# Shorter path for the last edge block: full-precision repeat of its hidden sums, with reordered pipeline steps on two engines

A Trainium2 kernel in raw Bass, reviewed for correctness before it was run.

## The reference

~~~python
import numpy as np
import jax
import jax.numpy as jnp
def _softmax(x, axis=-1):
    return jax.nn.softmax(x, axis=axis)
def _gelu(x):
    return jax.nn.gelu(x, approximate=True)
def _silu(x):
    return jax.nn.silu(x)
def _sigmoid(x):
    return jax.nn.sigmoid(x)
def _layernorm(x, axis=-1, eps=1e-05):
    m = jnp.mean(x, axis=axis, keepdims=True)
    v = jnp.var(x, axis=axis, keepdims=True)
    return (x - m) / jnp.sqrt(v + eps)
def _scatter_add(tgt, idx, src, axis=0):
    return tgt.at[idx].add(src)
def _segment_sum(src, seg, n):
    return jax.ops.segment_sum(src, seg, n)
kernel_name = 'mk_gnn_resnorm_d1_gnn_r32_1c1727'
def setup_inputs(seed: int=0):
    np.random.seed(seed)
    _w = jnp.asarray
    def _rec_inputs():
        import jax
        import jax.numpy as jnp
        _gk = jax.random.key(seed)
        x = -0.001812 + 1 * jax.random.normal(jax.random.fold_in(_gk, 1), (3125, 32), jnp.float32)
        _s = jax.random.randint(jax.random.fold_in(_gk, 2), (25000,), 0, 3125, jnp.int32)
        _d = jax.random.randint(jax.random.fold_in(_gk, 3), (25000,), 0, 3125, jnp.int32)
        _loop = jnp.arange(3125, dtype=jnp.int32)
        src = jnp.concatenate([_s, _d, _loop])
        dst = jnp.concatenate([_d, _s, _loop])
        _o = jnp.argsort(dst, stable=True)
        src = src[_o]
        dst = dst[_o]
        edge_attr_10 = jax.random.uniform(jax.random.fold_in(_gk, 12), (53125, 10), jnp.float32, 0.0, 0.999998)
        edge_attr_3 = 0.00158508 + 0.999651 * jax.random.normal(jax.random.fold_in(_gk, 13), (53125, 3), jnp.float32)
        edge_weight = jax.random.uniform(jax.random.fold_in(_gk, 14), (53125,), jnp.float32, 0.0, 0.999997)
        return (x, src, dst, edge_attr_10, edge_attr_3, edge_weight)
    x, src, dst, edge_attr_10, edge_attr_3, edge_weight = _rec_inputs()
    def _L0_gnn_setup():
        import jax, jax.numpy as jnp
        import numpy as np
        SQRT3 = 3.0 ** 0.5
        def _mlp(emb, w1, w2):
            h = jax.nn.relu(emb @ w1 / jnp.sqrt(jnp.float32(w1.shape[0])))
            return h @ w2 / jnp.sqrt(jnp.float32(w2.shape[0]))
        key = jax.random.key(seed)
        ks = jax.random.split(key, 10)
        N, E = (10000, 5000)
        x = jax.random.normal(ks[0], (N, 32), jnp.float32)
        edge_src = jax.random.randint(ks[1], (E,), 0, N)
        edge_dst = jax.random.randint(ks[2], (E,), 0, N)
        edge_vec = jax.random.normal(ks[3], (E, 3), jnp.float32)
        emb = jax.random.uniform(ks[4], (E, 10), jnp.float32)
        norm = jax.random.uniform(ks[5], (E,), jnp.float32)
        fc1_w1 = jax.random.normal(ks[6], (10, 16), jnp.float32)
        fc1_w2 = jax.random.normal(ks[7], (16, 512), jnp.float32)
        fc2_w1 = jax.random.normal(ks[8], (10, 16), jnp.float32)
        fc2_w2 = jax.random.normal(ks[9], (16, 384), jnp.float32)
        return dict(x=x, edge_src=edge_src, edge_dst=edge_dst, edge_vec=edge_vec, emb=emb, norm=norm, num_nodes=N, fc1_w1=fc1_w1, fc1_w2=fc1_w2, fc2_w1=fc2_w1, fc2_w2=fc2_w2)
    _L0_gnn_all = _L0_gnn_setup()
    _L0_gnn_in = {k: v for k, v in _L0_gnn_all.items() if k in ('fc1_w1', 'fc1_w2', 'fc2_w1', 'fc2_w2')}
    del _L0_gnn_all
    return {'x': x, 'src': src, 'dst': dst, 'edge_attr_10': edge_attr_10, 'edge_attr_3': edge_attr_3, 'edge_weight': edge_weight, 'L0_gnn_fc1_w1': _L0_gnn_in['fc1_w1'], 'L0_gnn_fc1_w2': _L0_gnn_in['fc1_w2'], 'L0_gnn_fc2_w1': _L0_gnn_in['fc2_w1'], 'L0_gnn_fc2_w2': _L0_gnn_in['fc2_w2']}
def reference(x, src, dst, edge_attr_10, edge_attr_3, edge_weight, L0_gnn_fc1_w1, L0_gnn_fc1_w2, L0_gnn_fc2_w1, L0_gnn_fc2_w2):
    import jax
    import jax.numpy as jnp
    def _L0_gnn_ref(x, edge_src, edge_dst, edge_vec, emb, norm, num_nodes, fc1_w1, fc1_w2, fc2_w1, fc2_w2):
        import jax, jax.numpy as jnp
        import numpy as np
        SQRT3 = 3.0 ** 0.5
        def _mlp(emb, w1, w2):
            h = jax.nn.relu(emb @ w1 / jnp.sqrt(jnp.float32(w1.shape[0])))
            return h @ w2 / jnp.sqrt(jnp.float32(w2.shape[0]))
        E = edge_vec.shape[0]
        r = edge_vec / jnp.linalg.norm(edge_vec, axis=1, keepdims=True)
        sh1 = SQRT3 * r
        xs, xd = (x[edge_src], x[edge_dst])
        s1 = jnp.concatenate([xs[:, :8], xd[:, :8]], axis=1)
        v1 = jnp.concatenate([xs[:, 8:].reshape(E, 8, 3), xd[:, 8:].reshape(E, 8, 3)], axis=1)
        w = _mlp(emb, fc1_w1, fc1_w2)
        Wss = w[:, 0:128].reshape(E, 16, 8)
        Wvv = w[:, 128:256].reshape(E, 16, 8)
        Wsv = w[:, 256:384].reshape(E, 16, 8)
        Wvs = w[:, 384:512].reshape(E, 16, 8)
        a1 = 1.0 / jnp.sqrt(32.0)
        vdot1 = jnp.einsum('euk,ek->eu', v1, sh1) / SQRT3
        s_t = a1 * (jnp.einsum('eu,euw->ew', s1, Wss) + jnp.einsum('eu,euw->ew', vdot1, Wvv))
        v_t = a1 * (jnp.einsum('eu,euw->ew', s1, Wsv)[:, :, None] * sh1[:, None, :] + jnp.einsum('euk,euw->ewk', v1, Wvs))
        w2 = _mlp(emb, fc2_w1, fc2_w2)
        Ass = w2[:, 0:64].reshape(E, 8, 8)
        Avv = w2[:, 64:128].reshape(E, 8, 8)
        Bss = w2[:, 128:192].reshape(E, 8, 8)
        Bvv = w2[:, 192:256].reshape(E, 8, 8)
        Csv = w2[:, 256:320].reshape(E, 8, 8)
        Cvs = w2[:, 320:384].reshape(E, 8, 8)
        a2 = 1.0 / jnp.sqrt(16.0)
        vdot2 = jnp.einsum('euk,ek->eu', v_t, sh1) / SQRT3
        scal = a2 * (jnp.einsum('eu,euw->ew', s_t, Ass) + jnp.einsum('eu,euw->ew', vdot2, Avv))
        gates = a2 * (jnp.einsum('eu,euw->ew', s_t, Bss) + jnp.einsum('eu,euw->ew', vdot2, Bvv))
        vecs = a2 * (jnp.einsum('eu,euw->ew', s_t, Csv)[:, :, None] * sh1[:, None, :] + jnp.einsum('euk,euw->ewk', v_t, Cvs))
        edge_out = jnp.concatenate([jnp.tanh(scal), (vecs * jnp.tanh(gates)[:, :, None]).reshape(E, 24)], axis=1)
        edge_out = edge_out * norm[:, None]
        return jax.ops.segment_sum(edge_out, edge_dst, num_segments=num_nodes)
    x = _layernorm(x + _L0_gnn_ref(x, src, dst, edge_attr_3, edge_attr_10, edge_weight, 3125, L0_gnn_fc1_w1, L0_gnn_fc1_w2, L0_gnn_fc2_w1, L0_gnn_fc2_w2), axis=-1)
    return x
_drawn_inputs = setup_inputs
def setup_inputs(seed=0):
    import zlib
    import numpy as np
    out = dict(_drawn_inputs(seed))
    spreads = {}
    factors = {}
    for name, (base, spread) in spreads.items():
        noise = np.random.default_rng([zlib.crc32(name.encode()), seed]).standard_normal(out[name].shape)
        drawn = base * np.exp(spread * noise) if base else spread * noise
        out[name] = jnp.asarray(drawn.astype(out[name].dtype))
    for name, factor in factors.items():
        out[name] = (out[name] * factor).astype(out[name].dtype)
    return out
~~~

## The kernel before

This version passed the check below.

Parts that the change does not touch are left out, as marked.

~~~python
import math
from contextlib import ExitStack
import concourse.bass as bass
from concourse import mybir
F32 = mybir.dt.float32
BF16 = mybir.dt.bfloat16
I32 = mybir.dt.int32
ALU = mybir.AluOpType
ACT = mybir.ActivationFunctionType
AX = mybir.AxisListType
N = 3125
E = 53125
D = 32
TE = 128
T = 4
BE = TE * T
NB = -(-E // BE)
EP = NB * BE
TILES = NB * T
WIN = 42
PARTS = 3
OH = 10
P = 125
NT = N // P
OC = 40
HID = 10
SB = 12
SUPERS = -(-NB // SB)
CHUNK = 32 * NT
CA = 16
CB = 4
KP = 5
TA = CA * T
HALVES = ((0, 13), (13, NT))
FIRST = 8
STRIPES = ((0, 112), (112, P))
SQRT3 = math.sqrt(3.0)
EPS = 1e-5
def program(nc, xp, xt, src_t, dst_t, dst_rows, base_col, bases_row, emb, vec_t, wgt, w1, w2a, w2b, out):
    ctx = ExitStack()
    with ctx:
        def sb(name, shape, dt=F32):
            return ctx.enter_context(nc.sbuf_tensor(name, shape, dt))
        def sem(name):
            return ctx.enter_context(nc.semaphore(name))
# ... lines 46 to 50 left out
        iota = sb("iota", [128, P])
        rank_i = sb("rank_i", [KP, WIN, PARTS], I32)
        rank = sb("rank", [KP, WIN, PARTS])
        rank_c = sb("rank_c", [KP, WIN, PARTS])
        rank_high = sb("rank_high", [KP, WIN, PARTS], BF16)
        spread_s = sb("spread_s", [KP, WIN, PARTS])
        spread = sb("spread", [KP, WIN, PARTS], BF16)
        strip_sum = sb("strip_sum", [128, D])
        sel_w = sb("sel_w", [128, 8])
        sel_g = sb("sel_g", [128, 4, 8])
        of_group = sb("of_group", [128, 4])
        of_part = sb("of_part", [128, 4])
        sum_m = sb("sum_m", [128, 4, 8])
        rep_m = sb("rep_m", [128, 4, 16, 8], BF16)
        less = [sb(f"less{n}", [128, 128], BF16) for n in range(2)]
        w_first = sb("w_first", [96, 2, 128], BF16)
        w_f = sb("w_f", [128, 128])
        w_z = sb("w_z", [128, 2, D])
        no_rows = sb("no_rows", [WIN, PARTS, D], BF16)
        place_r = [sb(f"place{n}", [KP, CB * BE], BF16) for n in range(3)]
        src_i = sb("src_i", [128, TILES], I32)
        dst_i = sb("dst_i", [128, TILES], I32)
        dst_f = sb("dst_f", [128, TILES])
        base_i = sb("base_i", [NB, 1], I32)
        base_f = sb("base_f", [NB, 1])
# ... lines 76 to 78 left out
        ext = sb("ext", [128, 1])
        misfits = sb("misfits", [1, 1], I32)
        e_dram = nc.dram_tensor("e_dram", (PARTS, NB * HID, BE), BF16, kind="Internal").ap()
        x_dram = nc.dram_tensor("x_dram", (N + WIN, PARTS, D), BF16, kind="Internal").ap()
        place_dram = nc.dram_tensor("place_dram", (KP, NB * BE), BF16, kind="Internal").ap()
# ... lines 84 to 88 left out
        e_in = sb("e_in", [SB * HID, BE])
        e_rest = sb("e_rest", [SB * HID, BE])
        e_part = sb("e_part", [SB * HID, PARTS, BE], BF16)
        fe_r = [sb(f"fe{n}", [128, T, 4, 32]) for n in range(2)]
        along_r = [sb(f"along{n}", [128, T, 3, 16]) for n in range(2)]
        f_r = [sb(f"f{n}", [128, BE]) for n in range(2)]
        h1_r = [sb(f"h1_{n}", [128, BE]) for n in range(2)]
        h2_r = [sb(f"h2_{n}", [128, BE]) for n in range(3)]
        p_s = sb("p_s", [128, 4, BE])
        z_s = sb("z_s", [128, 4, BE])
        u_r = [sb(f"u{n}", [128, BE]) for n in range(2)]
        v_s = sb("v_s", [128, BE], BF16)
        m1 = sb("m1", [128, T, 4, 16])
        m2 = sb("m2", [128, T, 2, 16])
        gsc = sb("gsc", [128, T, 16])
        m4 = sb("m4", [128, T, 3, 8])
        m5_r = [sb(f"m5_{n}", [128, T, 3, 8]) for n in range(2)]
        acc = sb("acc", [128, 4 * CHUNK])
        eo_all = sb("eo_all", [128, NB, T, OC])
        late = eo_all[:].rearrange("p b t c -> p (b t c)")
        at = [20 * T * OC]
        def early(rows, size):
            first = at[0]
            at[0] += size
            assert at[0] <= NB * T * OC
# ... lines 114 to 139 left out
        ps = ctx.enter_context(nc.psum_tensor("ps", [128, 8, 512], F32))
        f_ps = ps[:, 4, :]
        s2_ps = ps[:, 5, :]
        h1_ps = ps[:, 5, :]
        rows_ps = ps[:, 4, 0:T * D].rearrange("p (t d) -> p t d", t=T)
        h2_ps = ps[:, 6, :]
        v_ps = ps[:, 7, :]
        node_bank = {NB - 3: 4, NB - 2: 5}
        oht_ps = ps[0:WIN * PARTS, 6, :]
        ohs_ps = ps[:, 4, T * D:T * D + T * WIN].rearrange("p (t m) -> p t m", t=T)
        turned_ps = ps[:, 7, :]
        last_ps = ps[:, 0, :]
        src_loaded = sem("src_loaded")
        xt_loaded = sem("xt_loaded")
# ... lines 154 to 159 left out
        place_step = sem("place_step")
        spread_ready = sem("spread_ready")
        bases_loaded = sem("bases_loaded")
        weights_loaded = sem("weights_loaded")
        wgt_loaded = sem("wgt_loaded")
        nodes_loaded = sem("nodes_loaded")
        pool_consts = sem("pool_consts")
        zeroed = sem("zeroed")
        acc_zeroed = sem("acc_zeroed")
        setup_step = sem("setup_step")
        consts_ready = sem("consts_ready")
        rep_step = sem("rep_step")
        misfit_parts = sem("misfit_parts")
        misfit_sum = sem("misfit_sum")
        misfits_ready = sem("misfits_ready")
        warm_set = sem("warm_set")
        n2_ready = sem("n2_ready")
        r4_step = sem("r4_step")
        norm_ready = sem("norm_ready")
        x_part_ready = sem("x_part_ready")
        x_rest_ready = sem("x_rest_ready")
        x_stored = sem("x_stored")
        weights_ready = sem("weights_ready")
        place_ready = sem("place_ready")
        r4_ready = sem("r4_ready")
# ... lines 185 to 209 left out
        p_done = sem("p_done")
        s1_step = sem("s1_step")
        v_step = sem("v_step")
        rep_done = sem("rep_done")
        z_done = sem("z_done")
        s2_done = sem("s2_done")
        u_ready = sem("u_ready")
# ... lines 217 to 243 left out
        STEPS = range(-5, NB + 1)
# ... lines 245 to 436 left out
        def _(act):
# ... lines 438 to 445 left out
            def copy_f(m):
                act.wait_ge(f_turned, m + 1)
                if m >= 2:
                    act.wait_ge(g_done, m - 1)
                nc.scalar.copy(f_r[m % 2][:], f_ps).then_inc(f_copied, 1)
            def copy_u(k):
                act.wait_ge(s2_done, k + 1)
                if k >= 2:
                    act.wait_ge(tr_done, k - 1)
                nc.scalar.copy(u_r[k % 2][:], s2_ps).then_inc(u_ready, 1)
            def copy_sources(m):
                act.wait_ge(gathered[m % 4], 16 * T * (m // 4 + 1))
# ... lines 458 to 474 left out
            def part_of_v(m, n):
                act.wait_ge(s1_step, 3 * m + n + 1)
                nc.scalar.copy(v_s[:], v_ps).then_inc(v_step, 1)
            def hidden_1(m):
                act.wait_ge(h1_done, m + 1)
# ... lines 480 to 482 left out
            def hidden_2(m):
                act.wait_ge(h2_done, m + 1)
                if m >= 3:
                    act.wait_ge(z_done, m - 2)
                nc.scalar.activation(h2_r[m % 3][:], h2_ps, ACT.Relu, scale=1.0 / math.sqrt(10.0)).then_inc(h2_ready, 1)
            def part_of_emb(q, n):
# ... lines 489 to 493 left out
                else:
                    act.wait_ge(e_rest_ready, q + 1)
                nc.scalar.copy(e_part[0:rows, n, :], (e_in if n == 0 else e_rest)[0:rows]).then_inc(e_part_ready, 1)
            def later_emb(i):
                if i >= 3 and i % SB == 3 and i // SB + 1 < SUPERS:
                    part_of_emb(i // SB + 1, 0)
                if i >= 4 and i % SB == 4 and i // SB + 1 < SUPERS:
                    part_of_emb(i // SB + 1, 1)
            def part_of_x(n):
                if n == 0:
                    act.wait_ge(xt_loaded, 32)
                else:
                    act.wait_ge(x_rest_ready, n)
                nc.scalar.copy(x_part[:, :, n, :], xt_s if n == 0 else x_rest).then_inc(x_part_ready, 1)
            act.dma_start(dst_row_i, dst_rows).then_inc(dst_rows_loaded, 16)
            act.dma_start(base_i[:], base_col).then_inc(dst_rows_loaded, 16)
# ... lines 510 to 513 left out
            act.wait_ge(place_ready, 1)
            nc.scalar.copy(place_part[:, 0, :], place_f).then_inc(place_step, 1)
            act.wait_ge(place_ready, 2)
            nc.scalar.copy(place_part[:, 1, :], place_sq).then_inc(place_step, 1)
            part_of_x(1)
            part_of_emb(0, 0)
            part_of_x(2)
            part_of_emb(0, 1)
            act.wait_ge(n2_ready, 1)
            nc.scalar.activation(nrm_t[:, 0:TA], n2_t[:, 0:TA], ACT.Sqrt).then_inc(norm_ready, 1)
            act.wait_ge(e_part_ready, PARTS)
            act.dma_start(e_dram[:, 0:SB * HID, :].rearrange("n r e -> r n e"), e_part[0:SB * HID]).then_inc(e_stored, 16)
            copy_oht(0)
            act.wait_ge(emb_zeroed, 1)
            act.wait_ge(e_stored, 16)
            for first in (0, 32, 64):
                act.dma_start(emb_r[0][first:first + PARTS * HID], e_dram[:, 0:HID, :]).then_inc(emb_loaded[0], 16)
            for i in STEPS:
                if real(i):
                    hidden_2(i)
                if real(i):
                    part_of_v(i, 0)
                if real(i + 1):
                    hidden_1(i + 1)
                if real(i):
                    part_of_v(i, 1)
                if i == -1:
                    act.wait_ge(n2_ready, 2)
                    nc.scalar.activation(nrm_t[:, TA:TILES], n2_t[:, TA:TILES], ACT.Sqrt).then_inc(norm_ready, 1)
                if real(i + 3) and i < 2:
                    copy_sources(i + 3)
                if real(i + 3):
                    copy_rows(i + 3)
                if real(i + 3) and i >= 2:
                    copy_sources(i + 3)
                if real(i + 4):
                    copy_one_hot(i + 4)
                if real(i + 4) and i + 4 >= 1:
                    copy_oht(i + 4)
                if real(i):
                    part_of_v(i, 2)
                if real(i - 3):
                    tanhs(i - 3)
                if real(i - 1):
                    copy_u(i - 1)
                if real(i + 2):
                    copy_f(i + 2)
                later_emb(i)
            tanhs(NB - 2)
            tanhs(NB - 1)
            nc.scalar.activation(warmed[:], warm[:], ACT.Sqrt)
            for n, (first, end) in enumerate(HALVES):
# ... lines 566 to 575 left out
        def _(dve):
# ... lines 577 to 607 left out
            for n in range(3):
                last = nc.vector.memset(emb_r[n][:], 0.0)
            last.then_inc(emb_zeroed, 1)
            dve.wait_ge(pool_consts, 5)
            link(nc.vector.tensor_copy(rank[:], rank_i[:]))
# ... lines 613 to 617 left out
            link(nc.vector.tensor_copy(place_f, dst_row_i))
            link(nc.vector.tensor_scalar(place_f, place_f, base_f[:], None, ALU.subtract))
            nc.vector.engine_nop().then_inc(place_ready, 1)
            nc.vector.tensor_tensor(place_sq, place_f, place_f, ALU.mult).then_inc(place_ready, 1)
            rest_of_x(0)
            link(nc.vector.tensor_scalar(bad, place_f, float(WIN), None, ALU.is_ge))
            dve.wait_ge(place_step, 3)
            nc.vector.tensor_tensor(place_part[:, 2, :], place_sq, place_part[:, 1, :], ALU.subtract).then_inc(place_step, 1)
# ... lines 626 to 631 left out
            dve.wait_ge(misfit_sum, 1)
            nc.vector.tensor_copy(misfits[:], ps[0:1, 7, 0:1]).then_inc(misfits_ready, 1)
            link(nc.vector.tensor_tensor(rank_c[:], rank_c[:], rank_high[:], ALU.subtract))
            link(nc.vector.tensor_scalar(spread_s[:], rank[:], ident[0:KP, 0:1], 2.0, ALU.mult, ALU.mult))
            for row in (1, 2):
                link(nc.vector.tensor_scalar(spread_s[:], spread_s[:], ident[0:KP, row:row + 1], None, ALU.subtract))
            link(nc.vector.scalar_tensor_tensor(out=spread_s[:], in0=rank_high[:], scalar=ident[0:KP, 3:4], in1=spread_s[:],
                                                op0=ALU.mult, op1=ALU.add))
# ... lines 640 to 649 left out
            link(nc.vector.tensor_copy(w1_mid, w1_s))
            nc.vector.tensor_copy(w_first[32:64], w1_mid[32:64]).then_inc(weights_ready, 1)
            nc.vector.tensor_tensor(w_first[64:96], w1_s[64:96], w1_mid[64:96], ALU.subtract).then_inc(weights_ready, 1)
            link(nc.vector.tensor_scalar(w_f[:], w2a_s[:, 1, :], c1 * SQRT3, None, ALU.mult))
            nc.vector.scalar_tensor_tensor(out=w_f[:], in0=w2a_s[:, 0, :], scalar=c1, in1=w_f[:], op0=ALU.mult,
                                           op1=ALU.add).then_inc(weights_ready, 1)
            link(nc.vector.tensor_reduce(sel_w[:], ident[:].rearrange("p (j c) -> p c j", j=16), AX.X, ALU.add))
            link(nc.vector.memset(sum_m[:, 3:4, :], 0.0))
            nc.vector.tensor_copy(sum_m[:, 0:3, :], sel_w[:].unsqueeze(1).to_broadcast([128, 3, 8])).then_inc(consts_ready, 1)
            link(nc.vector.tensor_reduce(of_group[:], ident[:].rearrange("p (g c) -> p g c", g=4), AX.X, ALU.add))
            link(nc.vector.tensor_reduce(of_part[:], ident[:].rearrange("p (g n c) -> p n g c", g=4, n=4), AX.XY, ALU.add))
            nc.vector.tensor_scalar(less[1][:], ident[:], of_part[:, 2:3], -1.0, ALU.mult, ALU.mult).then_inc(rep_step, 1)
            link(nc.vector.tensor_tensor(of_part[:, 0:1], of_part[:, 0:1], of_part[:, 1:2], ALU.add))
            link(nc.vector.tensor_tensor(of_part[:, 1:2], of_part[:, 1:2], of_part[:, 2:3], ALU.add))
            link(nc.vector.tensor_tensor(of_part[:, 0:1], of_part[:, 0:1], of_part[:, 2:3], ALU.add))
            nc.vector.tensor_scalar(less[0][:], ident[:], of_part[:, 1:2], -1.0, ALU.mult, ALU.mult).then_inc(rep_step, 1)
            for g in range(4):
                link(nc.vector.tensor_scalar(sel_g[:, g, :], sel_w[:], of_group[:, g:g + 1], of_part[:, 0:1], ALU.mult, ALU.mult))
                nc.vector.tensor_copy(rep_m[:, g], sel_g[:, g, :].unsqueeze(1).to_broadcast([128, 16, 8])).then_inc(rep_step, 1)
            def late_constants():
                dve.wait_ge(weights_loaded, 48)
                link(nc.vector.tensor_scalar(w_z[:], w_z[:], c2, None, ALU.mult))
                nc.vector.tensor_scalar(w_z[:, 0, 16:24], w_z[:, 0, 16:24], SQRT3, None, ALU.mult).then_inc(weights_ready, 1)
                nc.vector.tensor_copy(iota[:], iota_i[:]).then_inc(consts_ready, 1)
                dve.wait_ge(dst_loaded, 16)
                nc.vector.tensor_copy(dst_f[:], dst_i[:]).then_inc(place_ready, 1)
                nc.vector.memset(acc[:], 0.0).then_inc(acc_zeroed, 1)
                link(nc.vector.tensor_reduce(strip_sum[:], ident[:].rearrange("p (g c) -> p c g", g=4), AX.X, ALU.add))
                nc.vector.tensor_scalar(centre[:], strip_sum[:], -1.0 / D, None, ALU.add).then_inc(consts_ready, 1)
            def products(m):
                dve.wait_ge(g_done, m + 1)
                dve.wait_ge(h1_ready, m + 1)
                nc.vector.tensor_tensor(p_s[:], ps[:, 0:4, :], h1_r[m % 2][:].unsqueeze(1).to_broadcast([128, 4, BE]),
                                        ALU.mult).then_inc(p_done, 1)
            def base_of(k):
                if k == 0:
                    dve.wait_ge(bases_loaded, 16)
                return dve.value_load(bases[0:1, k:k + 1], min_val=0, max_val=N - 1)
            def accumulate(k, base):
                dve.wait_ge(node_done, k + 1)
                if k == 0:
                    dve.wait_ge(acc_zeroed, 1)
                if k >= NB - 3:
                    dve.wait_ge(acc_done, k)
                nodes = acc[:, bass.ds(base, WIN)]
                nc.vector.tensor_tensor(nodes, nodes, ps[:, node_bank.get(k, 6), 0:WIN], ALU.add).then_inc(acc_done, 1)
            def gated(k):
                gates = eo_all[:, k, :, 0:16]
                dve.wait_ge(tanh_done, k + 1)
                if k == 0:
                    dve.wait_ge(wgt_loaded, 16)
                nc.vector.tensor_tensor(gates, gates, wgt_s[:, T * k:T * k + T].unsqueeze(2).to_broadcast([128, T, 16]),
                                        ALU.mult).then_inc(weighed, 1)
            def outputs(k):
                dve.wait_ge(weighed, k + 1)
                nc.vector.tensor_tensor(eo_all[:, k, :, 16:OC].rearrange("p t (u k) -> p t k u", k=3), m5_r[k % 2][:],
                                        eo_all[:, k, :, 0:8].unsqueeze(2).to_broadcast([128, T, 3, 8]),
                                        ALU.mult).then_inc(eo_done, 1)
            def sum_along(m):
                dve.wait_ge(directed, m + 1)
                nc.vector.tensor_reduce(fe_r[m % 2][:, :, 0, 16:32], along_r[m % 2][:].rearrange("p t k u -> p t u k"), AX.X, ALU.add
                                        ).then_inc(along_done, 1)
            def products2(k):
                dve.wait_ge(rep_done, k + 1)
                dve.wait_ge(h2_ready, k + 1)
                nc.vector.tensor_tensor(z_s[:], ps[:, 0:4, :], h2_r[k % 3][:].unsqueeze(1).to_broadcast([128, 4, BE]),
                                        ALU.mult).then_inc(z_done, 1)
            def gates(k):
                dve.wait_ge(tr_done, k + 1)
                if k == 0:
# ... lines 720 to 722 left out
                e_ps = (last_ps if k == NB - 1 else turned_ps).rearrange("p (t g c) -> p t g c", t=T, g=4)
                r = r4[:, T * k:T * k + T, 1:4].unsqueeze(3).to_broadcast([128, T, 3, 8])
                nc.vector.tensor_tensor(m4[:], e_ps[:, :, 0:1, 16:24].to_broadcast([128, T, 3, 8]), r,
                                        ALU.mult).then_inc(vec_step, 1)
                r = r4[:, T * k:T * k + T, :].unsqueeze(3).to_broadcast([128, T, 4, 16])
                nc.vector.tensor_tensor(m1[:], e_ps[:, :, :, 0:16], r, ALU.mult).then_inc(fin_step, 1)
                dve.wait_ge(vec_step, k + 1)
# ... lines 730 to 735 left out
            for i in STEPS[:-1]:
                if real(i):
                    products(i)
                if real(i - 3):
                    gates(i - 3)
                if real(i - 1):
                    products2(i - 1)
                if real(i - 5):
                    base = base_of(i - 5)
                if real(i - 4):
                    gated(i - 4)
                if real(i - 5):
                    accumulate(i - 5, base)
                if real(i - 3):
                    gate_sums(i - 3)
                if real(i - 4):
                    outputs(i - 4)
                if real(i + 2):
                    sum_along(i + 2)
                if i == 0:
                    late_constants()
                for step, at_step in enumerate((-2, -2, 0, 0, 0, 1, 1, 1)):
                    if i == at_step:
                        if step >= 1 and step != 2:
                            dve.wait_ge(r4_step, step if step < 2 else step - 1)
                        ins = directions(step, TA, TILES)
                        if step == 1:
                            ins.then_inc(n2_ready, 1)
                        elif step == 7:
                            ins.then_inc(r4_ready, 1)
                        else:
                            ins.then_inc(r4_step, 1)
            o, a, b, c, d = range(NB - 5, NB)
            flag = dve.value_load(misfits[0:1, 0:1], min_val=0, max_val=EP)
            bases_of = {k: base_of(k) for k in (o, a, b)}
            gated(a)
            outputs(a)
            gates(b)
            products2(d)
            gate_sums(b)
            gates(c)
            gated(b)
            gate_sums(c)
            outputs(b)
            accumulate(o, bases_of[o])
            bases_of.update((k, base_of(k)) for k in (c, d))
            gates(d)
            dve.wait_ge(tanh_done, NB - 1)
            gate_sums(d)
            accumulate(a, bases_of[a])
            gated(c)
            outputs(c)
            accumulate(b, bases_of[b])
            gated(d)
            outputs(d)
            accumulate(c, bases_of[c])
            accumulate(d, bases_of[d])
            with dve.If(flag):
                dve.wait_ge(acc_done, NB)
                dve.wait_ge(place_ready, 3)
                nc.vector.memset(acc[:], 0.0).then_inc(fb_step, 1)
                dve.wait_ge(fb_step, 1)
                with dve.Fori(0, NB) as i:
# ... lines 799 to 803 left out
                    with dve.Fori(0, NT) as m:
                        nc.vector.tensor_tensor(oh_w, iota[:].unsqueeze(1).to_broadcast([128, T, P]),
                                                dst_w[:].unsqueeze(2).to_broadcast([128, T, P]), ALU.is_equal).then_inc(fb_oh, 1)
                        dve.wait_ge(fb_oh, i * NT + m + 1)
                        nc.vector.tensor_scalar(dst_w[:], dst_w[:], -float(P), None, ALU.add).then_inc(fb_step, 1)
                        dve.wait_ge(fb_mm, i * NT + m + 1)
                        nodes = acc[0:D, bass.ds(m * P, P)]
                        nc.vector.tensor_tensor(nodes, nodes, ps[0:D, 0, 0:P], ALU.add).then_inc(fb_step, 1)
                        dve.wait_ge(fb_step, i * (2 + 2 * NT) + m * 2 + 5)
                nc.vector.engine_nop().then_inc(sums_ready, 1)
# ... lines 814 to 846 left out
        def _(pe):
            def spread_places(m):
# ... lines 849 to 858 left out
                nc.tensor.matmul(oht_ps, spread[:].rearrange("p m n -> p (m n)"), place_r[(m // CB) % 3][:, first:first + BE],
                                 start=True, stop=True).then_inc(oht_spread, 1)
            def spread_edges(m):
                pe.wait_ge(place_loaded[(m // CB) % 3], 16 * (m // (3 * CB) + 1))
# ... lines 863 to 871 left out
                for t in range(T):
                    last = nc.tensor.matmul(ohs_ps[:, t, :], place_r[(m // CB) % 3][:, first + TE * t:first + TE * t + TE],
                                            spread[:, :, 0], start=True, stop=True)
                last.then_inc(ohs_spread, 1)
            def turn_features(m):
                pe.wait_ge(along_done, m + 1)
                pe.wait_ge(rows_copied, min(m + 2, NB))
                pe.wait_ge(ohs_ready, min(m + 3, NB))
                for t in range(T):
                    last = nc.tensor.transpose(f_ps[:, TE * t:TE * t + TE],
                                               fe_r[m % 2][:, t].rearrange("p g c -> p (g c)"), ident[:])
                last.then_inc(f_turned, 1)
            def sum_1(m):
                pe.wait_ge(p_done, m + 1)
                if m == 0:
                    pe.wait_ge(consts_ready, 1)
                    pe.wait_ge(rep_step, 6)
                if m >= 3:
                    pe.wait_ge(e_free, m - 2)
                for g in range(4):
                    last = nc.tensor.matmul(v_ps[32 * g:32 * g + 32], sum_m[:].rearrange("p n c -> p (n c)"), p_s[:, g, :],
                                            start=True, stop=True)
                last.then_inc(s1_step, 1)
            def less_part(m, n):
                pe.wait_ge(v_step, 3 * m + n + 1)
                nc.tensor.matmul(v_ps, less[n][:], v_s[:], start=False, stop=True, skip_group_check=True).then_inc(s1_step, 1)
            def sum_2(k):
                pe.wait_ge(z_done, k + 1)
                if k == 0:
                    pe.wait_ge(weights_ready, 4)
                    pe.wait_ge(consts_ready, 3)
                pe.wait_ge(h1_ready, min(k + 3, NB))
                if k + 2 >= NB:
                    pe.wait_ge(u_ready, k)
                for g in range(4):
                    last = nc.tensor.matmul(s2_ps[32 * g:32 * g + 32], w_z[:, min(g, 1), :], z_s[:, g, :],
                                            start=True, stop=True)
                last.then_inc(s2_done, 1)
            def over_nodes(k):
                pe.wait_ge(eo_done, k + 1)
                if k == NB - 3:
                    pe.wait_ge(f_copied, NB)
                elif k == NB - 2:
                    pe.wait_ge(u_ready, NB)
                elif k == NB - 1:
                    pe.wait_ge(acc_done, NB - 3)
                elif k + 6 > NB:
                    pe.wait_ge(acc_done, k)
                pe.wait_ge(h2_ready, min(k + 6, NB))
                bank = node_bank.get(k, 6)
                for t in range(T):
                    last = nc.tensor.matmul(ps[32 * t:32 * t + 32, bank, 0:WIN], eo_all[:, k, t, 8:OC], ohs_r[k % OH][:, t, :],
                                            start=True, stop=True)
                last.then_inc(node_done, 1)
            def repeat(k):
                pe.wait_ge(p_done, min(k + 2, NB))
                pe.wait_ge(v_step, 3 * k + 3)
                for g in range(4):
                    last = nc.tensor.matmul(ps[:, g, :], rep_m[32 * g:32 * g + 32, g].rearrange("p j c -> p (j c)"), v_s[32 * g:32 * g + 32],
                                            start=True, stop=True)
                last.then_inc(rep_done, 1)
            def rows(m):
                pe.wait_ge(window_loaded[m % 3], 16 * (m // 3 + 1))
                pe.wait_ge(oht_copied, m + 1)
                if m == 1:
                    pe.wait_ge(rows_copied, 1)
                if m >= 2:
                    pe.wait_ge(f_copied, m - 1)
                for t in range(T):
                    last = nc.tensor.matmul(rows_ps[:, t, :], oht_r[m % 2][:, TE * t:TE * t + TE], window_r[m % 3][:],
                                            start=True, stop=True)
                last.then_inc(rows_done, 1)
            def turn(k):
                pe.wait_ge(u_ready, k + 1)
                bank = 0 if k == NB - 1 else 7
                if k < NB - 1:
                    pe.wait_ge(v_step, 3 * min(k + 3, NB))
                if 1 <= k < NB - 1:
                    pe.wait_ge(e_free, k)
                for t in range(T):
                    last = nc.tensor.transpose(ps[:, bank, TE * t:TE * t + TE], u_r[k % 2][:, TE * t:TE * t + TE], ident[:])
                last.then_inc(tr_done, 1)
            def hidden_1(m):
                pe.wait_ge(emb_loaded[m % 3], 48 * (m // 3 + 1))
                if m >= 3:
                    pe.wait_ge(u_ready, m - 2)
                nc.tensor.matmul(h1_ps, w_first[:, 0, :], emb_r[m % 3][:], start=True, stop=True).then_inc(h1_done, 1)
            def hidden_2(m):
                pe.wait_ge(oht_copied, min(m + 4, NB))
                if m + 3 >= NB:
                    pe.wait_ge(acc_done, m - 5)
                nc.tensor.matmul(h2_ps, w_first[:, 1, :], emb_r[m % 3][:], start=True, stop=True).then_inc(h2_done, 1)
            def first_layer(m):
                pe.wait_ge(f_copied, m + 1)
                if m >= 2:
                    pe.wait_ge(z_done, m - 1)
                for g in range(4):
                    last = nc.tensor.matmul(ps[:, g, :], w_f[32 * g:32 * g + 32], f_r[m % 2][32 * g:32 * g + 32],
                                            start=True, stop=True)
                last.then_inc(g_done, 1)
            def misfits_of_all():
                pe.wait_ge(pool_consts, 5)
                pe.wait_ge(misfit_parts, 1)
                nc.tensor.matmul(ps[0:1, 7, 0:1], ext[0:NB], ones[0:NB], start=True, stop=True).then_inc(misfit_sum, 1)
            def keep_warm(n):
                for _ in range(n):
                    nc.tensor.matmul(ps[:, 1, 0:128], ident[:], ident[:], start=True, stop=True)
            def nodes_themselves(h, pair):
                pe.wait_ge(nodes_loaded, 16)
                pe.wait_ge(consts_ready, 3)
                for g in pair:
                    nc.tensor.matmul(ps[32 * g:32 * g + 32, 2 + h, 0:CHUNK // 2], centre[32 * g:32 * g + 32],
                                     xt_n[32 * g:32 * g + 32, h * CHUNK // 2:(h + 1) * CHUNK // 2], start=True, stop=False)
            for i in STEPS:
                if i == -4:
                    pe.wait_ge(pool_consts, 5)
                    keep_warm(12)
                    misfits_of_all()
                    pe.wait_ge(misfits_ready, 1)
                    flag = pe.value_load(misfits[0:1, 0:1], min_val=0, max_val=EP)
                    spread_places(0)
                if real(i - 1):
                    repeat(i - 1)
                if real(i):
                    hidden_2(i)
                if real(i):
                    sum_1(i)
                if real(i - 5):
                    over_nodes(i - 5)
                if real(i + 4):
                    spread_edges(i + 4)
                if real(i + 3):
                    rows(i + 3)
                if i == -1:
                    pe.wait_ge(weights_ready, 3)
                    pe.wait_ge(misfits_ready, 1)
                if real(i + 1):
                    hidden_1(i + 1)
                if real(i + 1):
                    first_layer(i + 1)
                if real(i):
                    less_part(i, 0)
                if real(i + 4) and i + 4 >= 1:
                    spread_places(i + 4)
                if i == NB:
                    turn(i - 2)
                if real(i - 1):
                    sum_2(i - 1)
                if real(i):
                    less_part(i, 1)
                if real(i - 2) and i < NB:
                    turn(i - 2)
                if real(i + 2):
                    turn_features(i + 2)
            nodes_themselves(0, (0, 1))
            turn(NB - 1)
            over_nodes(NB - 4)
            over_nodes(NB - 3)
            nodes_themselves(0, (2, 3))
            nodes_themselves(1, (0, 1))
            over_nodes(NB - 2)
            nodes_themselves(1, (2, 3))
            over_nodes(NB - 1)
            keep_warm(2)
            with pe.If(flag):
                with pe.Fori(0, NB) as i:
                    with pe.Fori(0, NT) as m:
                        pe.wait_ge(fb_oh, i * NT + m + 1)
                        for t in range(T):
                            last = nc.tensor.matmul(ps[0:D, 0, 0:P], eo_s[:, t, :], oh_w[:, t, :],
                                                    start=(t == 0), stop=(t == T - 1))
                        last.then_inc(fb_mm, 1)
            with pe.Else():
                pe.nop()
            pe.wait_ge(sums_ready, 1)
            for h in range(2):
                for g in range(4):
                    first = g * CHUNK + h * CHUNK // 2
                    last = nc.tensor.matmul(ps[32 * g:32 * g + 32, 2 + h, 0:CHUNK // 2], centre[:],
                                            acc[:, first:first + CHUNK // 2], start=False, stop=True)
            last.then_inc(nodes_summed, 1)
def kernel(x, src, dst, edge_attr_10, edge_attr_3, edge_weight,
           L0_gnn_fc1_w1, L0_gnn_fc1_w2, L0_gnn_fc2_w1, L0_gnn_fc2_w2):
# ... lines 1055 to 1058 left out
    def padded(a, fill):
        a = np.asarray(a)
        tail = np.empty((EP - E,) + a.shape[1:], a.dtype)
        tail[:] = fill
        return np.concatenate([a, tail])
# ... lines 1064 to 1073 left out
    w1[:, 0:PARTS * HID, 0] = np.tile(np.repeat(w11, 8, axis=1), (PARTS, 1))
    w1[:, 0:PARTS * HID, 1] = np.tile(np.repeat(w21, 8, axis=1), (PARTS, 1))
# ... lines 1076 to 1091 left out
    for name, a in given.items():
        a = np.ascontiguousarray(a)
        arrays[f"in_{name}"] = a
        args[name] = nc.dram_tensor(f"in_{name}", a.shape, mybir.dt.from_np(a.dtype), kind="ExternalInput").ap()
    args["out"] = nc.dram_tensor("out_y", (N, D), F32, kind="ExternalOutput").ap()
# ... lines 1097 to 1100 left out
~~~

## The change

The change shortens the end of the pipeline, where the last block of edges has nothing left to overlap with. For that block the three-way bf16 split of `v_ps` is replaced by one fp32 copy, `v_last`, and one fp32 selection matmul with `rep_last`, which saves two trips between the tensor and scalar engines. The repeat of the last block is issued one step earlier, and the vector engine takes `gates(b)` and `products2(d)` first in its tail. In the steady loop the two `less_part` calls are issued earlier, so that the scalar engine gets its next input sooner.

~~~diff
--- before.py
+++ after.py
@@ -59,8 +59,9 @@
         sel_w = sb("sel_w", [128, 8])
         sel_g = sb("sel_g", [128, 4, 8])
         of_group = sb("of_group", [128, 4])
         of_part = sb("of_part", [128, 4])
+        first_copy = sb("first_copy", [128, 8])
         sum_m = sb("sum_m", [128, 4, 8])
         rep_m = sb("rep_m", [128, 4, 16, 8], BF16)
         less = [sb(f"less{n}", [128, 128], BF16) for n in range(2)]
         w_first = sb("w_first", [96, 2, 128], BF16)
@@ -97,8 +98,10 @@
         p_s = sb("p_s", [128, 4, BE])
         z_s = sb("z_s", [128, 4, BE])
         u_r = [sb(f"u{n}", [128, BE]) for n in range(2)]
         v_s = sb("v_s", [128, BE], BF16)
+        v_last = sb("v_last", [128, BE])
+        rep_last = sb("rep_last", [128, 16, 8])
         m1 = sb("m1", [128, T, 4, 16])
         m2 = sb("m2", [128, T, 2, 16])
         gsc = sb("gsc", [128, T, 16])
         m4 = sb("m4", [128, T, 3, 8])
@@ -168,8 +171,10 @@
         acc_zeroed = sem("acc_zeroed")
         setup_step = sem("setup_step")
         consts_ready = sem("consts_ready")
         rep_step = sem("rep_step")
+        last_selected = sem("last_selected")
+        v_last_copied = sem("v_last_copied")
         misfit_parts = sem("misfit_parts")
         misfit_sum = sem("misfit_sum")
         misfits_ready = sem("misfits_ready")
         warm_set = sem("warm_set")
@@ -530,13 +535,16 @@
                 act.dma_start(emb_r[0][first:first + PARTS * HID], e_dram[:, 0:HID, :]).then_inc(emb_loaded[0], 16)
             for i in STEPS:
                 if real(i):
                     hidden_2(i)
-                if real(i):
+                if i == NB - 1:
+                    act.wait_ge(s1_step, 3 * i + 1)
+                    nc.scalar.copy(v_last[:], v_ps).then_inc(v_last_copied, 1)
+                elif real(i):
                     part_of_v(i, 0)
                 if real(i + 1):
                     hidden_1(i + 1)
-                if real(i):
+                if real(i) and i < NB - 1:
                     part_of_v(i, 1)
                 if i == -1:
                     act.wait_ge(n2_ready, 2)
                     nc.scalar.activation(nrm_t[:, TA:TILES], n2_t[:, TA:TILES], ACT.Sqrt).then_inc(norm_ready, 1)
@@ -549,9 +557,9 @@
                 if real(i + 4):
                     copy_one_hot(i + 4)
                 if real(i + 4) and i + 4 >= 1:
                     copy_oht(i + 4)
-                if real(i):
+                if real(i) and i < NB - 1:
                     part_of_v(i, 2)
                 if real(i - 3):
                     tanhs(i - 3)
                 if real(i - 1):
@@ -658,8 +666,9 @@
             nc.vector.tensor_copy(sum_m[:, 0:3, :], sel_w[:].unsqueeze(1).to_broadcast([128, 3, 8])).then_inc(consts_ready, 1)
             link(nc.vector.tensor_reduce(of_group[:], ident[:].rearrange("p (g c) -> p g c", g=4), AX.X, ALU.add))
             link(nc.vector.tensor_reduce(of_part[:], ident[:].rearrange("p (g n c) -> p n g c", g=4, n=4), AX.XY, ALU.add))
             nc.vector.tensor_scalar(less[1][:], ident[:], of_part[:, 2:3], -1.0, ALU.mult, ALU.mult).then_inc(rep_step, 1)
+            link(nc.vector.tensor_scalar(first_copy[:], sel_w[:], of_part[:, 0:1], None, ALU.mult))
             link(nc.vector.tensor_tensor(of_part[:, 0:1], of_part[:, 0:1], of_part[:, 1:2], ALU.add))
             link(nc.vector.tensor_tensor(of_part[:, 1:2], of_part[:, 1:2], of_part[:, 2:3], ALU.add))
             link(nc.vector.tensor_tensor(of_part[:, 0:1], of_part[:, 0:1], of_part[:, 2:3], ALU.add))
             nc.vector.tensor_scalar(less[0][:], ident[:], of_part[:, 1:2], -1.0, ALU.mult, ALU.mult).then_inc(rep_step, 1)
@@ -675,8 +684,11 @@
                 nc.vector.tensor_copy(dst_f[:], dst_i[:]).then_inc(place_ready, 1)
                 nc.vector.memset(acc[:], 0.0).then_inc(acc_zeroed, 1)
                 link(nc.vector.tensor_reduce(strip_sum[:], ident[:].rearrange("p (g c) -> p c g", g=4), AX.X, ALU.add))
                 nc.vector.tensor_scalar(centre[:], strip_sum[:], -1.0 / D, None, ALU.add).then_inc(consts_ready, 1)
+            def select_last():
+                dve.wait_ge(rep_step, 6)
+                nc.vector.tensor_copy(rep_last[:], first_copy[:].unsqueeze(1).to_broadcast([128, 16, 8])).then_inc(last_selected, 1)
             def products(m):
                 dve.wait_ge(g_done, m + 1)
                 dve.wait_ge(h1_ready, m + 1)
                 nc.vector.tensor_tensor(p_s[:], ps[:, 0:4, :], h1_r[m % 2][:].unsqueeze(1).to_broadcast([128, 4, BE]),
@@ -751,8 +763,10 @@
                 if real(i - 4):
                     outputs(i - 4)
                 if real(i + 2):
                     sum_along(i + 2)
+                if i == 6:
+                    select_last()
                 if i == 0:
                     late_constants()
                 for step, at_step in enumerate((-2, -2, 0, 0, 0, 1, 1, 1)):
                     if i == at_step:
@@ -765,14 +779,14 @@
                             ins.then_inc(r4_ready, 1)
                         else:
                             ins.then_inc(r4_step, 1)
             o, a, b, c, d = range(NB - 5, NB)
-            flag = dve.value_load(misfits[0:1, 0:1], min_val=0, max_val=EP)
-            bases_of = {k: base_of(k) for k in (o, a, b)}
+            gates(b)
+            products2(d)
             gated(a)
             outputs(a)
-            gates(b)
-            products2(d)
+            bases_of = {k: base_of(k) for k in (o, a, b)}
+            flag = dve.value_load(misfits[0:1, 0:1], min_val=0, max_val=EP)
             gate_sums(b)
             gates(c)
             gated(b)
             gate_sums(c)
@@ -929,8 +943,16 @@
                 for g in range(4):
                     last = nc.tensor.matmul(ps[:, g, :], rep_m[32 * g:32 * g + 32, g].rearrange("p j c -> p (j c)"), v_s[32 * g:32 * g + 32],
                                             start=True, stop=True)
                 last.then_inc(rep_done, 1)
+            def repeat_last():
+                pe.wait_ge(z_done, NB - 1)
+                pe.wait_ge(v_last_copied, 1)
+                pe.wait_ge(last_selected, 1)
+                for g in range(4):
+                    last = nc.tensor.matmul(ps[:, g, :], rep_last[32 * g:32 * g + 32].rearrange("p j c -> p (j c)"),
+                                            v_last[32 * g:32 * g + 32], start=True, stop=True)
+                last.then_inc(rep_done, 1)
             def rows(m):
                 pe.wait_ge(window_loaded[m % 3], 16 * (m // 3 + 1))
                 pe.wait_ge(oht_copied, m + 1)
                 if m == 1:
@@ -943,10 +965,12 @@
                 last.then_inc(rows_done, 1)
             def turn(k):
                 pe.wait_ge(u_ready, k + 1)
                 bank = 0 if k == NB - 1 else 7
-                if k < NB - 1:
-                    pe.wait_ge(v_step, 3 * min(k + 3, NB))
+                if k < NB - 3:
+                    pe.wait_ge(v_step, 3 * (k + 3))
+                elif k < NB - 1:
+                    pe.wait_ge(v_last_copied, 1)
                 if 1 <= k < NB - 1:
                     pe.wait_ge(e_free, k)
                 for t in range(T):
                     last = nc.tensor.transpose(ps[:, bank, TE * t:TE * t + TE], u_r[k % 2][:, TE * t:TE * t + TE], ident[:])
@@ -989,9 +1013,9 @@
                     misfits_of_all()
                     pe.wait_ge(misfits_ready, 1)
                     flag = pe.value_load(misfits[0:1, 0:1], min_val=0, max_val=EP)
                     spread_places(0)
-                if real(i - 1):
+                if real(i - 1) and i < NB:
                     repeat(i - 1)
                 if real(i):
                     hidden_2(i)
                 if real(i):
@@ -1006,21 +1030,23 @@
                     pe.wait_ge(weights_ready, 3)
                     pe.wait_ge(misfits_ready, 1)
                 if real(i + 1):
                     hidden_1(i + 1)
+                if real(i) and i < NB - 1:
+                    less_part(i, 0)
                 if real(i + 1):
                     first_layer(i + 1)
-                if real(i):
-                    less_part(i, 0)
                 if real(i + 4) and i + 4 >= 1:
                     spread_places(i + 4)
-                if i == NB:
+                if real(i) and i < NB - 1:
+                    less_part(i, 1)
+                if i >= NB - 1:
                     turn(i - 2)
+                if i == NB - 1:
+                    repeat_last()
                 if real(i - 1):
                     sum_2(i - 1)
-                if real(i):
-                    less_part(i, 1)
-                if real(i - 2) and i < NB:
+                if real(i - 2) and i < NB - 1:
                     turn(i - 2)
                 if real(i + 2):
                     turn_features(i + 2)
             nodes_themselves(0, (0, 1))
~~~

## The check

The check is the build for the chip, then a run in the instruction-level simulator with its race detector on. The run must end, and the outputs must be finite and agree with the reference within bounds. The ways it can end:

A. it passes
B. a data race: two accesses to the same memory (SBUF, PSUM or DRAM) that nothing orders, a PSUM bank conflict among them
C. a semaphore race: a wait that different increments can meet, or an increment or clear that is not ordered with a wait and can change what the wait sees
D. deadlock or hang: instructions wait on each other for ever, whether the build finds the cycle, the simulator stops, or the run times out
E. NaN or inf turns up in an output or on the way
F. wrong values: finite, but they differ from the reference by more than the check allows
G. a read of memory that was never written or still holds another tile's data, or an access out of bounds
H. the build refuses the kernel: no space, an operand or instruction that the hardware rules do not allow, or a check of the builder such as low-precision accumulation
I. the chip stops the program with an error

## The review, before the run

NB = 104, so the last block is 103 and `STEPS` ends at 104.

**Selection numerics: safe.** `first_copy` is taken before `of_part[:, 0:1]` is overwritten, and `link` orders it. It is therefore 1 only where p%8 == c in copy 0 of each 32-row group. `sum_1` writes all 32 rows of each group, so `v_last` is fully defined. Both operands of the new matmul are fp32, with K = 32 at starts 0/32/64/96, the same slices that `first_layer` uses.

**`rep_last`: safe.** `select_last` runs once, at i == 6. `rep_step` reaches 2 + 4 = 6, and PE waits for `last_selected` 1.

**Counts: safe.**
- `s1_step` is 3·103 + 1 after `sum_1(103)`, which is what ACT waits for.
- `v_step` ends at 309. The largest remaining waits are `repeat(102)` and `turn(100)`, both 309.
- `rep_done` gets 103 from `repeat` and 1 from `repeat_last`, so 104 for `products2(103)`.

**Bank 7: safe.** `turn(101)` and `turn(102)` wait for `v_last_copied`. `turn(102)` also waits for `e_free` 102, which `gates(101)` gives.

**Banks 0–3: safe.** `repeat(102)` waits for `p_done` 104. `repeat_last` waits for `z_done` 103, so `products2(102)` has finished reading. `nodes_themselves` and `turn(103)` come after `sum_2(103)`, which waits for `z_done` 104.

**Moved `less_part` calls: no deadlock found.** They need only `part_of_v(i, 0)` and `part_of_v(i, 1)`. ACT reaches those after `hidden_2(i)` and `hidden_1(i + 1)`, and PE has already issued both of their matmuls.

**SBUF: likely safe.** The new buffers add about 2.6 KB per partition. A rough sum of the visible buffers stays under the limit.

**`z_s`: not safe.** There is one `z_s`. `products2(k)` writes it and `sum_2(k)` reads it. Before overwriting, `products2` waits only for `rep_done, k + 1` and `h2_ready, k + 1`; it has no wait on `s2_done`.

In the old order that was enough. `repeat(k)` stood at the top of PE step k + 1, after `sum_2(k - 1)` of step k. `rep_done` k + 1 therefore implied that the previous reader of `z_s` had finished. The protection was program order on PE and nothing else.

At i = NB − 1 = 103 the new PE order is `turn(101)`, `repeat_last()`, `sum_2(102)`. `repeat_last` raises `rep_done` to 104 while `sum_2(102)` has yet to read block 102's `z_s`. In the DVE tail, `gates(b)` (b = 101) is followed at once by `products2(d)` (d = 103). It needs `rep_done` 104 and `h2_ready` 104, and then writes all of `z_s`.

Other possible orderings:
- `gates(101)` waits for `tr_done` 102 from `turn(101)`. Formerly that turn followed `sum_2(102)`; now it precedes it.
- `h2_ready` 104 comes from ACT's `hidden_2(103)`, which needs only `h2_done` and `z_done` 102.
- `u_ready` 103 does follow `sum_2(102)`, but no visible DVE wait before `products2(d)` depends on it.

The overlap is also real in time. All waits of `sum_2(102)` are already met when `repeat_last` ends, so its four fp32 512-column matmuls start just as DVE is released. DVE writes 2048 fp32 elements per partition at about one per cycle, roughly 2.1 µs. PE takes several microseconds over its four slices if each fp32 matmul needs several passes. DVE can then replace `z_s[:, 1]` to `z_s[:, 3]` before PE reads them, so block 102 would get mixed data. The race detector should report the unordered write and read first.

A wait on `s2_done >= k` in `products2`, a second `z_s`, or issuing `sum_2(102)` before `repeat_last` would close it.

The place that deserves least trust is `repeat_last()` standing ahead of `sum_2(i - 1)`.

A 4%, B 89%, C 1%, D 2%, E 0.5%, F 2%, G 0.5%, H 1%, I 0%.

Forecast: B.

## The result

The version failed with a data race.

~~~text
RaceCondition: Single-core race (core 0)
WRITE(z_s) without proper synchronization with prior op READ(z_s) which is PE instruction #4240, but this WRITE is only synchronized with PE instructions through #4239.
Prior Instruction I-22976 :  PE Matmult wait:S[u_ready]>=102 out=[dt.float32@ps_set+2560:[[4096, 32], [1, 512]]] in=[dt.float32@z_s_set:[[2048, 128], [1, 512]], dt.float32@w_z_set:[[64, 128], [1, 32]]] start_tensor_calc=True stop_tensor_calc=True tile_size=(128, 32) tile_position=(0, 0) 
Current Instruction I-15211 : DVE TensorTensor wait:S[h2_ready]>=104 out=[dt.float32@z_s_set:[[2048, 128], [1, 2048]]] in=[dt.float32@ps_set:[[4096, 128], [1, 2048]], dt.float32@h2_1_set:[[512, 128], [0, 4], [1, 512]]] op=AluOpType.mult  update:S[z_done]++1
~~~

## The repair

A later version passed the same check. Against the failing version:

~~~diff
--- before.py
+++ after.py
@@ -718,19 +718,20 @@
                                         eo_all[:, k, :, 0:8].unsqueeze(2).to_broadcast([128, T, 3, 8]),
                                         ALU.mult).then_inc(eo_done, 1)
             def sum_along(m):
                 dve.wait_ge(directed, m + 1)
                 nc.vector.tensor_reduce(fe_r[m % 2][:, :, 0, 16:32], along_r[m % 2][:].rearrange("p t k u -> p t u k"), AX.X, ALU.add
                                         ).then_inc(along_done, 1)
             def products2(k):
                 dve.wait_ge(rep_done, k + 1)
                 dve.wait_ge(h2_ready, k + 1)
-                nc.vector.tensor_tensor(z_s[:], ps[:, 0:4, :], h2_r[k % 3][:].unsqueeze(1).to_broadcast([128, 4, BE]),
+                z = p_s if k == NB - 1 else z_s
+                nc.vector.tensor_tensor(z[:], ps[:, 0:4, :], h2_r[k % 3][:].unsqueeze(1).to_broadcast([128, 4, BE]),
                                         ALU.mult).then_inc(z_done, 1)
             def gates(k):
                 dve.wait_ge(tr_done, k + 1)
                 if k == 0:
                     dve.wait_ge(r4_ready, 1)
                 if k == CA:
                     dve.wait_ge(r4_ready, 2)
                 e_ps = (last_ps if k == NB - 1 else turned_ps).rearrange("p (t g c) -> p t g c", t=T, g=4)
                 r = r4[:, T * k:T * k + T, 1:4].unsqueeze(3).to_broadcast([128, T, 3, 8])
@@ -912,19 +913,19 @@
             def sum_2(k):
                 pe.wait_ge(z_done, k + 1)
                 if k == 0:
                     pe.wait_ge(weights_ready, 4)
                     pe.wait_ge(consts_ready, 3)
                 pe.wait_ge(h1_ready, min(k + 3, NB))
                 if k + 2 >= NB:
                     pe.wait_ge(u_ready, k)
                 for g in range(4):
-                    last = nc.tensor.matmul(s2_ps[32 * g:32 * g + 32], w_z[:, min(g, 1), :], z_s[:, g, :],
+                    last = nc.tensor.matmul(s2_ps[32 * g:32 * g + 32], w_z[:, min(g, 1), :], (p_s if k == NB - 1 else z_s)[:, g, :],
                                             start=True, stop=True)
                 last.then_inc(s2_done, 1)
             def over_nodes(k):
                 pe.wait_ge(eo_done, k + 1)
                 if k == NB - 3:
                     pe.wait_ge(f_copied, NB)
                 elif k == NB - 2:
                     pe.wait_ge(u_ready, NB)
                 elif k == NB - 1:
~~~

## Which parts matter

Each of these was run through the same check:

- only the part of the repair at lines 727 to 727 (from `nc.vector.tensor_tensor(z_s[:], ps[:, 0:4, :], h2_r[k % 3][:].unsqueez`) of the failing version: gave wrong values ("output 0 (3125, 32): relative error 4.127e-02 (under 2e-2 is asked for); farthest at (3106, 7): 1.5094832181930542 for -1.4160716533660889")
- only the part of the repair at lines 921 to 921 (from `last = nc.tensor.matmul(s2_ps[32 * g:32 * g + 32], w_z[:, min(g, 1), :`) of the failing version: failed with a data race, as before

## Why

`z_s` is a single buffer. `products2(k)` on the vector engine writes it and `sum_2(k)` on the tensor engine reads it. Before it overwrites the buffer, `products2` has only `dve.wait_ge(rep_done, k + 1)` and `dve.wait_ge(h2_ready, k + 1)`. Neither names `s2_done`, the semaphore that `sum_2` raises.

The version before was safe through tensor-engine program order. NB is 104. `sum_2(102)` ran in step 103 and `repeat(103)` at the top of step 104. So `rep_done` at 104 implied that the read of block 102's `z_s` was over.

The change breaks this order. At i = 103 the tensor engine now issues `turn(101)`, `repeat_last()` and then `sum_2(102)`. `repeat_last` raises `rep_done` to 104 before `sum_2(102)` reads. Its own `pe.wait_ge(z_done, NB - 1)` shows that `products2(102)` has left banks 0–3; it says nothing of the reader of `z_s`.

No other visible edge replaces the lost one:
- `tr_done` 102, awaited by `gates(101)`, comes from `turn(101)`, which is also ahead of `sum_2(102)`.
- `h2_ready` 104 comes from the scalar engine's `hidden_2(103)`, which needs `h2_done` 104 and `z_done` 101.

The message fits term by term. Among the `sum_2` calls, `u_ready` 102 is the wait of k = 102 alone. The output offset 2560 is 5·512, which is bank 5 (`s2_ps`). The read covers the first 512 columns of `z_s` at tile position (0, 0), so it is the g = 0 matmul. The write waits for `h2_ready` 104 and reads `h2_1`; 103 % 3 is 1, so it is `products2(103)`. The vector engine was known to follow the tensor engine only through #4239, one instruction short of that read.

The repair sends the last block's products to `p_s` and lets `sum_2(103)` read `p_s`. This is a cure. After `products2(102)` the visible code never writes `z_s` again in the pipeline, so `sum_2(102)` has nothing to race with. `p_s` is free by then: its last reader, `sum_1(103)`, stands before `repeat_last` on the tensor engine. `repeat_last` also waits for `v_last_copied`, which the scalar engine gives only after `s1_step` reaches 310. So `rep_done` 104 covers that read. `sum_2(103)` still waits for `z_done` 104.

The runs of parts divide the work. Changing only the read (line 921) leaves the write on `z_s`, and the race stays. Changing only the write (line 727) removes the race, but `sum_2(103)` then reads block 102's products. That gave a relative error of 4.127e-02, farthest at node 3106. Edges are sorted by destination and the last block holds edges 52736 to 53124, so a node near the top of 3125 fits. Both lines are needed.

The passing version keeps everything else in the change: the fp32 selection, the moved `less_part` calls, the new `turn` waits and the new vector-engine tail. None of these needed repair. Whether the race would arise with the old tail order of `gates(b)` and `products2(d)` is not run. A wait for `s2_done` in `products2`, or `sum_2(102)` ahead of `repeat_last`, is also not run.

## On a chip

The fault could do harm on a chip: the vector engine may replace slices of `z_s` before the tensor engine has read them, and block 102 would then get mixed sums with nothing in the code to notice it. This rests on the code and on the Trainium skill, "Trainium Architecture — The Big Picture", which says that engines run in parallel and that unsynchronised access to the same memory is a real hazard. No chip run is shown, and whether the two accesses would overlap there in time is not settled.

## The review in hindsight

The review was right, and it named the pair the tool reported: `products2(103)` writing against `sum_2(102)` reading. The deciding step was to ask what had ordered the single `z_s` before the change. It found no `s2_done` wait in `products2`, saw that "The protection was program order on PE and nothing else", and then wrote out the new order at i = 103. It went on to rule out `tr_done`, `h2_ready` and `u_ready` as substitutes before concluding.

There is one slip. The review says that ACT's `hidden_2(103)` "needs only `h2_done` and `z_done` 102". The line is `act.wait_ge(z_done, m - 2)`, which gives 101 for m = 103. The conclusion does not change, because neither value says anything about `sum_2(102)`.

Of its three suggested cures, "a second `z_s`" is in substance what the repair does, using the idle `p_s`. The timing estimate was not needed: the message reports a missing order and shows no corrupted value.

## What to carry to other kernels

When a change issues a producer earlier on one engine, list every buffer whose reuse was safe only because that engine did something else first. A semaphore increment cannot vouch for work that its engine issues after it, so moving it ahead of a read takes away whatever cover it gave that read to its waiters. A wait added for one resource, here `z_done` for the PSUM banks, need not cover another, here the reader of `z_s`. When a buffer is swapped to remove such a race, move writer and reader together: moving only the writer gave wrong values here, and moving only the reader left the race.
